# A change to a kernel

A Trainium2 kernel in raw Bass. Each change is traced through the code before it is run; then its result is given, and at the end why.

## The inputs

From the reference program:

~~~python
kernel_name = 'mk_early_fusion_d2_tok_img768_r4_1d703c'
~~~

The reference program's inputs, by name, type and shape:

~~~text
x: float32 [32, 3, 128, 128]
txt: float32 [32, 32, 192]
L0_tok_weight: float32 [192, 3, 16, 16]
L0_tok_move_bias: float32 [3]
L0_attn_Wq: float32 [192, 192]
L0_attn_bq: float32 [192]
L0_attn_Wk: float32 [192, 192]
L0_attn_bk: float32 [192]
L0_attn_Wv: float32 [192, 192]
L0_attn_bv: float32 [192]
L0_attn_Wo: float32 [192, 192]
L0_attn_bo: float32 [192]
L0_ffn_slots: float32 [64, 192]
L0_ffn_scale: float32 [64]
L0_ffn_fc1_weight: float32 [64, 192, 768]
L0_ffn_fc1_bias: float32 [64, 768]
L0_ffn_fc2_weight: float32 [64, 768, 192]
L0_ffn_fc2_bias: float32 [64, 192]
L0_ffn_norm_weight: float32 [192]
L1_attn_Wq: float32 [192, 192]
L1_attn_Wk: float32 [192, 192]
L1_attn_Wv: float32 [192, 192]
L1_ffn_Wr: float32 [192, 8]
L1_ffn_W1: float32 [8, 192, 768]
L1_ffn_b1: float32 [8, 768]
L1_ffn_W2: float32 [8, 768, 192]
L1_ffn_b2: float32 [8, 192]
~~~

## The kernel

This version passes the check below. Parts that the changes do not touch are left out, as marked.

~~~python
from contextlib import ExitStack
import itertools
import math
import numpy as np
import concourse.bass as bass
from concourse import mybir
F32 = mybir.dt.float32
BF16 = mybir.dt.bfloat16
F32R = mybir.dt.float32r
ALU = mybir.AluOpType
ACT = mybir.ActivationFunctionType
AX = mybir.AxisListType
B = 32
T_IMG, T_TXT = 64, 32
T = T_IMG + T_TXT
D = 192
HALF = D // 2
PATCH, CIN = 16, 3
KP = CIN * PATCH * PATCH
KC = KP // 128
NH, DH = 12, 16
HH = NH // 2
HPAD = 32
# ... lines 24 to 26 left out
def slot_rows():
    rows = np.arange(NS)
# ... lines 29 to 33 left out
NS = 64
F = 768
FC = F // 128
GS = 8
NGR = NS // GS
SC = 4
SH = NS // 2
KQ = D // 64
UNIT = 2 * KQ * F
NU = 7
PER = 4
NE = 8
NW1, NW2K = NE * F, NE * D
NW2 = FC * NW2K
# ... lines 48 to 58 stand in the diff
    eng.wait_ge(sem, b * per + per)
def reused(eng, sem, b, depth, per=1):
    if not isinstance(b, int) or b >= depth:
        eng.wait_ge(sem, b * per - (depth - 1) * per)
def steps(eng, n, stages, unroll=UNROLL, depth=UNROLL):
    last = max(lag for _, lag in stages)
    first = -(-(last + depth) // unroll) * unroll
    for t in range(first):
        for stage, lag in stages:
# ... lines 68 to 75 left out
        for stage, lag in stages:
# ... lines 77 to 80 left out
        for stage, lag in stages:
# ... lines 82 to 95 left out
def build(nc, A):
    with ExitStack() as ctx:
        g = Prog(nc)
        def sem(name):
            return ctx.enter_context(nc.semaphore(name))
        def sb(name, shape, dt=F32):
            return ctx.enter_context(nc.sbuf_tensor(name, shape, dt))
# ... lines 103 to 109 stand in the diff
        g.nmr = sb("nmr", [T, B])
        g.lnt = sb("lnt", [T, 4, B])
        g.late = sb("late", [128, 6 * D + 4 * D + T + 2 * NE])
        g.a1 = dict(zip(("wqkv", "cos", "sin", "nsin", "mask", "wr"),
                        carve(g.late, ([HALF, 2, 3 * D], [T, 2 * D], [T, D], [T, D], [T, T], [HALF, 2, NE]))))
        g.s_a1, g.s_means = sem("s_a1"), sem("s_means")
        NF = NU - 2
        assert NW + NW2K == NF * UNIT and 4 * NW2K == B * D
        held = ExitStack()
        g.flat = held.enter_context(nc.sbuf_tensor("flat", [128, NF * UNIT + B * D], F32))
        g.ring = [g.flat[:, u * UNIT:(u + 1) * UNIT] for u in range(NF)]
        g.h = g.flat[0:T, NF * UNIT:].rearrange("p (b d) -> p b d", d=D)
# ... lines 122 to 127 stand in the diff
        with ExitStack() as lists:
            def small(name, shape):
                return lists.enter_context(nc.sbuf_tensor(name, shape, F32))
            with ExitStack() as layer0:
                def small0(name, shape):
                    return layer0.enter_context(nc.sbuf_tensor(name, shape, F32))
# ... lines 134 to 137 left out
                with ExitStack() as weights:
                    def weight(name, shape):
                        return weights.enter_context(nc.sbuf_tensor("a_" + name, shape, F32))
# ... lines 141 to 150 left out
                soft_moe(nc, A, g)
            g.clear_sems()
            held.close()
            expert_weights(nc, g, held)
            g.lg = small("t_lg", [T, B, NE])
            g.colsum = small("t_colsum", [T, NE])
            g.iota, g.padrow = small("iota", [128, 128]), small("padrow", [128, 2])
            g.before, g.tokid = small("before", [T, T]), small("tokid", [T, B])
            g.s_rw = g.phase_sem("s_rw")
            attention1(nc, A, g)
            route(nc, A, g)
        expert_tiles(nc, A, g)
        held.close()
def carve(whole, shapes):
    at = 0
    for rows, *rest in shapes:
        size = math.prod(rest)
        part = whole[0:rows, at:at + size]
        yield part if len(rest) == 1 else part.rearrange("p (a b) -> p a b", a=rest[0]) if len(rest) == 2 else (
            part.rearrange("p (a b c) -> p a b c", a=rest[0], b=rest[1]))
        at += size
def layernorm_scale(eng_v, eng_s, g, s):
    st = g.stats
    mean, half_diff, var, sq = (g.lnt[:, i, :] for i in range(4))
    if eng_v is not None:
        v = eng_v
        v.tensor_tensor(mean, st[:, :, 1], st[:, :, 4], ALU.add).then_inc(s, 1)
        v.tensor_tensor(half_diff, st[:, :, 1], st[:, :, 4], ALU.subtract).then_inc(s, 1)
# ... lines 179 to 192 left out
def expert_weights(nc, g, held):
    def halves(name, shape):
        return held.enter_context(nc.sbuf_tensor("w_" + name, shape, F32R))
    names = ("a", "b", *range(FC))
    size = {n: NW1 if n in ("a", "b") else NW2K for n in names}
# ... lines 198 to 214 stand in the diff
        if gr + 1 < NGR:
            pairs.append((gr + 1, 0))
        pairs.append((gr, 2))
    return [(gr, part + i) for gr, part in pairs for i in range(2)]
ORDER = use_order()
TURN = {unit: u for u, unit in enumerate(ORDER)}
def load_unit(sp, A, g, u):
    gr, part = ORDER[u]
# ... lines 223 to 231 left out
def load_attention0(sp, A, g):
    w = g.a0
    sp.dma_start(w["sl"][:, :], A["slots"]).then_inc(g.s_slw, 16)
    sp.dma_start(w["sl_scale"][:, :], A["slot_scale"].unsqueeze(1)).then_inc(g.s_slw, 16)
    sp.dma_start(g.nw[:, :], A["norm_w"].unsqueeze(0).broadcast_to([T, D])).then_inc(g.s_slw, 16)
# ... lines 237 to 243 left out
def attention0(nc, A, g):
    CH = 4
    NQ = B // CH
    NU_ROWS = 12
    LAG = 5
    LAST = B + LAG + 5
    NTOKI = B * T_IMG
    CHT = 512
    NCH = NTOKI // CHT
    TPC = CHT // 128
    SPC = CHT // T_IMG
    with ExitStack() as ctx:
        def sem(name):
            return g.phase_sem("a_" + name)
        def sb(name, shape, dt=F32):
            return ctx.enter_context(nc.sbuf_tensor("a_" + name, shape, dt))
# ... lines 260 to 264 left out
        last = g.ring[NU - 2]
# ... lines 266 to 294 left out
        s_x = [sem(f"x{c}") for c in range(NCH)]
# ... lines 296 to 300 left out
        s_xn, s_bo, s_xTp, s_xTs, s_qp, s_kp, s_vp, s_qs, s_ks, s_vs = (
            sem(n) for n in ("xn", "bo", "xTp", "xTs", "qp", "kp", "vp", "qs", "ks", "vs"))
        s_sc, s_mx, s_sub, s_exp, s_sum = (sem(n) for n in ("sc", "mx", "sub", "exp", "sum"))
# ... lines 304 to 332 left out
        def wide(small, n):
            return small.unsqueeze(2).broadcast_to([small.shape[0], small.shape[1], n])
# ... lines 335 to 394 left out
            def add_bias(b):
                pool.wait_ge(s_xn, b + 1)
                pool.tensor_tensor(g.h[:, b, :], g.h[:, b, :], bo[:, :], ALU.add).then_inc(s_bo, 1)
# ... lines 398 to 490 left out
                def stage(b):
                    act.wait_ge(s_pTp, b * NG + r + 1)
                    if b >= 1:
                        act.wait_ge(s_oTp, b)
                    act.activation(pT[:, r, :, :], bank_pT(b, r).rearrange("p (h t) -> p h t", t=T), ACT.Copy).then_inc(s_pTs, 1)
# ... lines 496 to 768 left out
            def turn(r):
                def stage(b):
                    if r == 0:
                        pe.wait_ge(s_exp, b + 1)
                    if b == B - 1:
                        pe.wait_ge(s_pTs, b * NG)
                    elif b or r:
                        pe.wait_ge(s_pTs, b * NG + r)
                    for j in range(HG):
                        mm = pe.transpose(bank_pT(b, r)[:, j * T:(j + 1) * T], p[:, b % 2, r * HG + j, :], g.ident[0:T, 0:T])
                    mm.then_inc(s_pTp, 1)
                return stage
# ... lines 781 to 895 left out
        def sb(name, shape, dt=F32):
            return ctx.enter_context(nc.sbuf_tensor("m_" + name, shape, dt))
# ... lines 898 to 900 left out
def slot_ffn(nc, A, g):
    with ExitStack() as ctx:
        def sem(name):
            return g.phase_sem("f_" + name)
        def sb(name, shape, dt=F32):
            return ctx.enter_context(nc.sbuf_tensor("f_" + name, shape, dt))
        NCK = 2 * FC
        N2 = F // 2
        hid = sb("hid", [128, 2, F])
# ... lines 910 to 916 left out
        s_b1, s_b2, s_h1, s_hid_a, s_hid_v, s_hTp, s_hb, s_gelu, s_y2p, s_y2s = (
            sem(n) for n in ("b1", "b2", "h1", "hid_a", "hid_v", "hTp", "hb", "gelu", "y2p", "y2s"))
        b_h = [[g.ps[:, 2 * n + r, 0:N2] for r in range(2)] for n in range(2)]
        b_hT = [g.ps[:, 4 + q, :] for q in range(3)]
        b_y = g.ps[:, 7, 0:2 * D].rearrange("p (m d) -> p m d", m=4)
# ... lines 922 to 974 left out
            def add_bias(gr):
                for q in range(3):
                    v.wait_ge(s_hTp, 3 * gr + q + 1)
                    if gr >= 1:
                        v.wait_ge(s_y2p, 2 * gr)
                    v.tensor_tensor(hT[:, 4 * q:4 * q + 4, :].rearrange("p k (c b) -> p k c b", c=SC),
                                    b_hT[q].rearrange("p (k c b) -> p k c b", k=4, c=SC),
                                    b1[:, gr, 4 * q:4 * q + 4, :].unsqueeze(3).broadcast_to([128, 4, SC, B]),
                                    ALU.add).then_inc(s_hb, 1)
# ... lines 984 to 999 left out
        def _(pe):
# ... lines 1001 to 1004 left out
            def first(gr):
                w1 = [landed(gr, i).rearrange("p (c k f) -> p c k f", c=2, k=KQ) for i in range(2)]
                if gr >= 1:
                    pe.wait_ge(s_hid_a, 2 * gr)
                    pe.wait_ge(s_hid_v, 2 * gr)
                for n in range(2):
                    for k in range(KQ):
                        for c in range(SC):
                            for r in range(2):
                                rows = slice(64 * r, 64 * r + 64)
                                mm = pe.matmul(b_h[n][r][B * c:B * (c + 1), :], g.yT[rows, k, SC * gr + c, :],
                                               w1[c // 2][rows, c % 2, k, n * N2:(n + 1) * N2],
                                               start=(k == 0), stop=(k == KQ - 1), tile_position=(64 * r, B * c))
                    mm.then_inc(s_h1, 1)
            def turn(gr):
                pe.wait_ge(s_hid_a, 2 * gr + 2)
                pe.wait_ge(s_hid_v, 2 * gr + 2)
                for q in range(3):
                    if gr >= 1:
                        pe.wait_ge(s_hb, 3 * (gr - 1) + q + 1)
                    for m in range(4):
                        r, k = (4 * q + m) // FC, (4 * q + m) % FC
                        mm = pe.transpose(b_hT[q][:, 128 * m:128 * (m + 1)], hid[:, r, 128 * k:128 * (k + 1)], g.ident[:, :])
                    mm.then_inc(s_hTp, 1)
            def second(gr):
                for r in range(2):
                    w2 = landed(gr, 2 + r).rearrange("p (c k d) -> p c k d", c=SC, k=FC)
                    pe.wait_ge(s_gelu, 3 * gr + 2 + r)
                    if gr >= 1:
                        pe.wait_ge(s_y2s, gr)
                    for j in range(2):
                        for k in range(FC):
                            for quad in range(4):
                                c, half = 2 * j + quad % 2, quad // 2
                                mm = pe.matmul(b_y[32 * quad:32 * quad + 32, 2 * r + j, :],
                                               hT[:, FC * r + k, B * c:B * (c + 1)],
                                               w2[:, c, k, half * HALF:(half + 1) * HALF], start=(k == 0),
                                               stop=(k == FC - 1), tile_position=(0, 32 * quad))
                    mm.then_inc(s_y2p, 1)
# ... lines 1044 to 1051 left out
            for part, bank in enumerate(b_mean):
                at = 2 * D * part
# ... lines 1054 to 1056 left out
def attention1(nc, A, g):
    with ExitStack() as ctx:
        def sem(name):
            return g.phase_sem("b_" + name)
        def sb(name, shape, dt=F32):
            return ctx.enter_context(nc.sbuf_tensor("b_" + name, shape, dt))
# ... lines 1063 to 1074 left out
        s_keep, s_hTp, s_hTs, s_gp, s_gs, s_ones = (
            sem(n) for n in ("keep", "hTp", "hTs", "gp", "gs", "ones"))
        (s_xTp, s_xTs, s_qk, s_v, s_vs, s_ra, s_rot, s_rTp, s_rTs, s_sc, s_msk, s_mx, s_nm, s_exp, s_rs,
         s_pTp, s_pTs, s_o, s_res, s_st, s_ln) = (sem(n) for n in (
             "xTp", "xTs", "qk", "v", "vs", "ra", "rot", "rTp", "rTs", "sc", "msk", "mx", "nm", "exp", "rs",
             "pTp", "pTs", "o", "res", "st", "ln"))
        b_x = g.ps[0:HALF, 0, 0:2 * T].rearrange("p (k t) -> p k t", k=2)
# ... lines 1082 to 1087 left out
        b_hT = g.ps[0:HALF, 7, 0:2 * T].rearrange("p (k t) -> p k t", k=2)
# ... lines 1089 to 1093 left out
        PART = 8
        s_cmm, s_cres, s_cst, s_lnv, s_lnl, s_lnr, s_csp, s_css, s_wc = (
            sem(n) for n in ("cmm", "cres", "cst", "lnv", "lnl", "lnr", "csp", "css", "wc"))
        block = ctx.enter_context(nc.Block())
        @block.sync
        def _(sp):
            sp.wait_ge(s_cmm, B)
            sp.dma_start(g.iota[:, :], A["iota"]).then_inc(g.s_rw, 16)
            sp.dma_start(g.padrow[:, :], A["padrow"]).then_inc(g.s_rw, 16)
# ... lines 1103 to 1108 stand in the diff
                v.wait_ge(s_cmm, b + 1)
                two = g.h[:, b, :].rearrange("p (two d) -> p two d", two=2)
                v.tensor_tensor(two, g.ps[0:T, 2 * (b % NB):2 * (b % NB) + 2, 0:HALF], two, ALU.add).then_inc(s_cres, 1)
# ... lines 1112 to 1114 left out
            def variance(c):
                part = slice(c * PART, (c + 1) * PART)
# ... lines 1117 to 1119 left out
                v.tensor_tensor(half_diff, st[:, :, 1], st[:, :, 4], ALU.subtract).then_inc(s_lnv, 1)
# ... lines 1121 to 1126 left out
            def rotate(b, i):
# ... lines 1128 to 1132 left out
                scale = g.rstd[:, bass.ds(b, 1)]
# ... lines 1134 to 1174 left out
        def _(pool):
# ... lines 1176 to 1187 left out
            def split_low(b, i):
                n = b - SPLIT_AT
                if 0 <= n < len(g.pieces):
                    _, full, hi, lo = g.pieces[n]
# ... lines 1192 to 1251 left out
        def _(pe):
            for b in range(B):
                if b >= NB:
                    pe.wait_ge(s_cres, b - NB + 1)
                for half in range(2):
                    rows = slice(NS * half, NS * half + NS)
# ... lines 1258 to 1298 left out
            def turn_h(b, i):
# ... lines 1300 to 1304 left out
                mm.then_inc(s_hTp, 1)
# ... lines 1306 to 1320 left out
def route(nc, A, g):
    with ExitStack() as ctx:
        def sem(name):
            return g.phase_sem("r1_" + name)
        def sb(name, shape, dt=F32):
            return ctx.enter_context(nc.sbuf_tensor("r1_" + name, shape, dt))
        iota, padrow, before, tokid = g.iota, g.padrow, g.before, g.tokid
        ones = sb("ones", [T, 256])
        m = sb("m", [T, 2, B])
# ... lines 1330 to 1336 stand in the diff
        place = sb("place", [T, 2, B])
        tile = sb("tile", [T, 2, B])
        row = sb("row", [T, 2, B])
        NP = 8
        PART = NPAIR // NP
        b1s = sb("b1s", [128, NE * F // 128])
        b1_hi = sb("b1_hi", [128, NE * F // 128], F32R)
        b1_lo = sb("b1_lo", [128, NE * F // 128], F32R)
        s_b1, s_b1h, s_b1l = sem("b1"), sem("b1h"), sem("b1l")
        ohp = sb("ohp", [T, 2, PART, 128], F32R)
# ... lines 1347 to 1353 stand in the diff
        MAGIC = 1.5 * 2 ** 23
        b_intra = g.ps[0:T, 0, 0:256].rearrange("p (e b) -> p e b", e=NE)
        b_cnt = g.ps[0:T, 1, 0:256].rearrange("p (e b) -> p e b", e=NE)
        b_list = g.ps[:, 2, 0:4 * NTILES].rearrange("p (c n) -> p c n", c=4)
        block = ctx.enter_context(nc.Block())
        @block.sync
        def _(sp):
            sp.dma_start(A["out"][0:NTOK, :].rearrange("(b t) d -> t b d", t=T), g.h[:, :, :]).then_inc(s_h, 16)
            sp.dma_start(b1s[:, :], A["moe_b1"].rearrange("e (q f) -> (e q) f", f=NE * F // 128)).then_inc(s_b1, 16)
            sp.wait_ge(s_zero, 1)
            sp.dma_start(A["out"][NTOK:NTOK + 128, :], zero[:, 0:D]).then_inc(s_tab, 16)
            sp.dma_start(A["xtab"][NTOK:NTOK + 128, :], zero[:, :]).then_inc(s_tab, 16)
            rows = A["xtab"][0:NTOK, :].rearrange("(b t) d -> t b d", t=T)
            for q in range(4):
                sp.wait_ge(s_norm, (q + 1) * B // 4)
                part = slice(q * B // 4, (q + 1) * B // 4)
                sp.dma_start(rows[:, part, 0:D], g.h[:, part, :]).then_inc(s_tab, 16)
                sp.dma_start(rows[:, part, D:DX], g.h[:, part, 2 * 64:D]).then_inc(s_tab, 16)
            sp.wait_ge(s_tab, 10 * 16)
            sp.wait_ge(g.s_b1r, 32)
        @block.gpsimd
        def _(pool):
            pool.memset(ones[:, :], 1.0).then_inc(s_ones, 1)
            pool.memset(zero[:, :], 0.0).then_inc(s_zero, 1)
# ... lines 1378 to 1387 stand in the diff
                pool.wait_ge(s_occ, q + 1)
                occ = info[:, q % 2, :, 0, :].bitcast(F32)
                cols = slice(PART * (q % half), PART * (q % half) + PART)
                pool.tensor_tensor(info[:, q % 2, :, 1, :], occ, tokid[:, cols].unsqueeze(2).broadcast_to([T, PART, NTILES]),
                                   ALU.mult).then_inc(s_info, 1)
                pool.tensor_tensor(info[:, q % 2, :, 3, :], occ, c_lo[:, q // half, cols].bitcast(F32).unsqueeze(
                    2).broadcast_to([T, PART, NTILES]), ALU.mult).then_inc(s_info, 1)
        @block.scalar
        def _(act):
# ... lines 1397 to 1399 left out
            act.activation(b1_hi[:, :], b1s[:, :], ACT.Copy).then_inc(s_b1h, 1)
            act.wait_ge(s_h, 16)
            with act.Fori(0, B // UNROLL) as j:
                for i in range(UNROLL):
                    hb = g.h[:, bass.ds(j * UNROLL + i, 1), :]
                    act.activation(hb, hb, ACT.Identity, scale=g.rstd[:, bass.ds(j * UNROLL + i, 1)],
                                   bias=g.nmr[:, bass.ds(j * UNROLL + i, 1)]).then_inc(s_norm, 1)
            act.wait_ge(s_tab, 10 * 16)
            for _, full, hi, _ in g.late_pieces:
                act.activation(hi, full, ACT.Copy).then_inc(g.s_hi, 1)
        @block.vector
        def _(v):
            done = [0]
            def link(ins):
                done[0] += 1
                ins.then_inc(s_v, 1)
                v.wait_ge(s_v, done[0])
            def wide(x, n):
                return x.unsqueeze(2).broadcast_to([x.shape[0], x.shape[1], n])
# ... lines 1419 to 1434 left out
            v.tensor_tensor(ex[:, :], m[:, 1, :], m[:, 0, :], ALU.subtract).then_inc(s_d, 1)
# ... lines 1436 to 1444 left out
            upto_, n_, tiles, ctiles, shift = (e8[:, i, :] for i in range(5))
            start = e8[:, 5, :]
            link(v.tensor_copy(upto_, cum[:, :, B - 1]))
# ... lines 1448 to 1459 stand in the diff
            for k in range(2):
                link(v.tensor_tensor(key[:, :, :], pos[:, :, :].rearrange("p e b -> p b e"), oh[:, k, :, :], ALU.mult))
                link(v.tensor_reduce(place[:, k, :], key[:, :, :], AX.X, ALU.add))
# ... lines 1463 to 1469 left out
            v.tensor_tensor(c_lo[:, :, :], c[:, :, :], c_hi[:, :, :].bitcast(F32), ALU.subtract).then_inc(s_clo, 1)
            for q in range(NP):
                cols = slice(PART * q, PART * q + PART)
                if q >= 2:
                    v.wait_ge(s_part, q - 1)
                v.tensor_tensor(info[:, q % 2, :, 0, :], iota[0:T, 0:NTILES].unsqueeze(1).broadcast_to([T, PART, NTILES]),
                                wide(flat(tile)[:, cols], NTILES), ALU.is_equal).then_inc(s_occ, 1)
                v.tensor_tensor(ohp[:, q % 2, :, :], iota[0:T, :].unsqueeze(1).broadcast_to([T, PART, 128]),
                                wide(flat(row)[:, cols], 128), ALU.is_equal).then_inc(s_ohp, 1)
# ... lines 1479 to 1486 stand in the diff
            link(v.tensor_copy(lst[:, 0, :], b_list[:, 0, :]))
            link(v.scalar_tensor_tensor(lst[:, 1, :], lst[:, 0, :], padrow[:, 1:2], b_list[:, 1, :], ALU.mult, ALU.add))
            link(v.tensor_scalar(g.idx[:, :], lst[:, 1, :], padrow[:, 0:1], None, ALU.add))
            link(v.tensor_copy(g.cw[:, :], b_list[:, 2, :]))
            link(v.tensor_tensor(g.cw[:, :], b_list[:, 3, :], g.cw[:, :], ALU.add))
        @block.tensor
        def _(pe):
            pe.wait_ge(s_both, 1)
# ... lines 1495 to 1497 left out
            for q in range(NP):
                pe.wait_ge(s_ohp, 2 * q + 2)
                pe.wait_ge(s_info, 2 * q + 2)
                for j in range(PART):
                    mm = pe.matmul(b_list, ohp[:, q % 2, j, :], info[:, q % 2, j, :, :], start=(q == 0 and j == 0),
                                   stop=(q == NP - 1 and j == PART - 1))
                mm.then_inc(s_list if q == NP - 1 else s_part, 1)
def expert_tiles(nc, A, g):
    with ExitStack() as ctx:
        def sem(name):
# ... lines 1508 to 1548 stand in the diff
                if t == NX - 1:
                    for n in on_pool:
# ... lines 1551 to 1585 stand in the diff
                v.wait_ge(g.s_hi, n_early + n + 1)
                _, full, hi, lo = g.late_pieces[n]
                v.tensor_tensor(lo, full, hi.bitcast(F32), ALU.subtract).then_inc(s_lo_v, 1)
# ... lines 1589 to 1670 stand in the diff
    xs = np.zeros_like(x)
    xs[:, :, 1:, 1:] = x[:, :, :-1, :-1]
# ... lines 1673 to 1676 left out
    q = {
# ... lines 1678 to 1680 left out
        "tok_move": np.tile(a["L0_tok_move_bias"], KP // CIN).reshape(KC, 128).T,
# ... lines 1682 to 1689 left out
    rows = slot_rows()
# ... lines 1691 to 1703 left out
    q["causal"] = np.where(np.tril(np.ones((T, T), bool)), 0.0, -1e30).astype(np.float32)
    q["a1_wqkv"] = np.concatenate([a["L1_attn_Wq"], a["L1_attn_Wk"], a["L1_attn_Wv"]], 1)
    q.update({"moe_wr": a["L1_ffn_Wr"], "moe_b1": a["L1_ffn_b1"], "moe_b2": a["L1_ffn_b2"]})
    w1, w2 = a["L1_ffn_W1"].transpose(1, 0, 2).reshape(D, NW1), a["L1_ffn_W2"]
    q["moe_w"] = np.concatenate([w1[:128], np.concatenate([w1[128:], w1[128:]], 0),
                                 w2.reshape(NE, FC, 128, D).transpose(2, 1, 0, 3).reshape(128, NW2)], 1)
    q["iota"] = np.tile(np.arange(128, dtype=np.float32), (128, 1))
    pad = NTOK + np.arange(128, dtype=np.float32)
    q["padrow"] = np.stack([pad, -pad], 1)
    q["before"] = np.triu(np.ones((T, T), np.float32), 1)
    q["tokid"] = (np.arange(T)[:, None] + T * np.arange(B)[None, :]).astype(np.float32)
    wo = np.zeros((2, HG, 2, DH, D), np.float32)
    heads = a["L0_attn_Wo"].reshape(NH, DH, D)
    for r in range(NG):
        for s in range(HG):
            wo[r // 2, s, r % 2] = heads[head_at(r, s)]
    q["a0_wo"] = wo.reshape(2 * 128, D)
    return {k: np.ascontiguousarray(v) for k, v in q.items()}
def declare(nc, arrays):
    A = {k: nc.dram_tensor(f"in_{k}", v.shape, mybir.dt.from_np(v.dtype), kind="ExternalInput").ap()
# ... lines 1724 to 1729 stand in the diff
    from concourse.bass_utils import run_bass_kernel_spmd as run
    arrays = lay_out(inputs)
# ... lines 1732 to 1735 left out
~~~

## The check

Each version is built for the chip and then run in the instruction-level simulator with its race detector on. The run must end, and the outputs must be finite and agree with the reference within bounds. A version can fail by a data race, a semaphore race, a deadlock, NaN or inf, wrong values, a read of memory that it has not written, or a refusal by the build. The simulator fills memory that was never written with NaN and refuses most reads of bytes that still belong to an earlier tile. The race detector takes semaphore waits and drains, with what follows from them, as order. Queue order serves between TensorE's matmuls and transposes, except in the row-tile case below; on another engine it does not order a compute instruction's write after an earlier compute instruction's read, whatever the distance. It also counts as data races, when nothing orders them, two engines on one PSUM bank and 32-partition quadrant, reads included; two matmuls from different row tiles of one tiling mode into one bank and quadrant; and two Pool instructions in which different Q7 cores both read or both write the same 16 partitions, the cores being counted from each operand's start partition. A wait on an engine's compute instruction covers its earlier compute instructions. Most reads of SBUF or PSUM bytes last written under another tensor's name are refused, padding included.

## Change 1, to the kernel above

~~~diff
--- before.py
+++ after.py
@@ -48,11 +48,14 @@
 NW = 2 * NW1 + NW2
 PIECE = F
 DX = 4 * 64
-NTILES = 55
+MT = 256
+NWB = 4
+NTB = 31
+NTILES = 2 * NTB
 NTOK = B * T
 NX = 4
 NPAIR = 2 * B
-assert NTILES >= (2 * NTOK + NE * 127) // 128 and UNIT == SC * FC * D
+assert NTB >= (2 * NTOK + NE * (MT - 1)) // MT and UNIT == SC * FC * D
 EPS = 1e-5
 UNROLL = 4
 def item(eng, sem, b, per=1):
@@ -103,7 +106,7 @@
         g.ident = sb("ident", [128, 128])
         g.idx = sb("idx", [128, NTILES], mybir.dt.uint32)
         g.cw = sb("cw", [128, NTILES])
-        g.te = sb("te", [128, NTILES], mybir.dt.int32)
+        g.te = sb("te", [128, NTB], mybir.dt.int32)
         g.s_const = sem("s_const")
         g.stats = sb("stats", [T, B, 6])
         g.rstd = sb("rstd", [T, B])
@@ -122,6 +125,8 @@
         g.s_e, g.s_hi, g.s_lo, g.s_top, g.s_b1r = (sem(n) for n in ("s_e", "s_hi", "s_lo", "s_top", "s_b1r"))
         g.s_x = [sem(f"s_x{i}") for i in range(NX)]
         g.s_add = sem("s_add")
+        g.s_w1d = sem("s_w1d")
+        g.s_w1 = [sem(f"s_w1_{i}") for i in range(NWB)]
         g.s_ring = [sem(f"s_ring{i}") for i in range(NU)]
         psum = ctx.enter_context(nc.psum_tensor("psum", [128, 8, 512], F32))
         g.ps = psum
@@ -198,17 +203,17 @@
     full = {n: g.flat[:, at:at + size[n]] for n, at in zip(names, itertools.accumulate(size.values(), initial=0))}
     lo = {n: halves(f"lo_{n}", [128, size[n]])[:, :] for n in ("a", "b")}
     pairs = halves("pairs", [128, 2, FC, NW2K])
-    hi = {n: halves(f"hi_{n}", [128, size[n]])[:, :] for n in ("a", "b")}
+    last = halves("hi_ab", [128, 2 * NW1])
+    hi = {n: last[:, i * NW1:(i + 1) * NW1] for i, n in enumerate(("a", "b"))}
+    g.w1_buf = [last[:, i * 4 * F:(i + 1) * 4 * F].rearrange("p (m f) -> p m f", m=4) for i in range(NWB)]
     for k in range(FC):
         lo[k], hi[k] = pairs[:, 0, k, :], pairs[:, 1, k, :]
-    g.w_lo = {n: lo[n].rearrange("p (e f) -> p e f", e=NE) for n in ("a", "b")}
-    g.w_hi = {n: hi[n].rearrange("p (e f) -> p e f", e=NE) for n in ("a", "b")}
+    g.w1_parts = [part.rearrange("p (e f) -> p e f", e=NE) for part in (lo["a"], hi["a"], lo["b"], hi["b"])]
     g.w_pairs = pairs[:, :, :, :].rearrange("p two k (e d) -> p two k e d", e=NE)
     def pieces(some):
         return [(n == "b", *(w[n][:, c:c + PIECE] for w in (full, hi, lo))) for n in some for c in range(0, size[n], PIECE)]
     g.pieces = pieces(("b", "a", 0, FC - 1))
     g.late_pieces = pieces(range(1, FC - 1))
-    g.b1_rows = hi["b"][64:66, :]
 def use_order():
     pairs = [(0, 0)]
     for gr in range(NGR):
@@ -1103,6 +1108,16 @@
             sp.dma_start(g.before[:, :], A["before"]).then_inc(g.s_rw, 16)
             sp.dma_start(g.tokid[:, :], A["tokid"]).then_inc(g.s_rw, 16)
             sp.dma_start(g.flat[:, 0:NW], A["moe_w"]).then_inc(g.s_e, 16)
+            for first, (low, high) in ((2, (2, 3)), (0, (0, 1))):
+                done = NE if first else 2 * NE
+                sp.wait_ge(g.s_hi, done)
+                sp.wait_ge(g.s_lo, done)
+                if first:
+                    sp.wait_ge(g.s_top, NE)
+                for m in (low, high):
+                    for rows in ((slice(0, 64), slice(66, 128)) if m == 3 else (slice(0, 128),)):
+                        sp.dma_start(A["w1tab"][:, rows, m * F:(m + 1) * F].rearrange("e p f -> p e f"),
+                                     g.w1_parts[m][rows, :, :].bitcast(F32)).then_inc(g.s_w1d, 16)
         @block.vector
         def _(v):
             def add_slots(b):
@@ -1330,7 +1345,7 @@
         ex = sb("ex", [T, B])
         c = sb("c", [T, 2, B])
         key, oh, both, cnt, cum, zero, tef, lst = carve(g.late, (
-            [T, B, NE], [T, 2, B, NE], [T, B, NE], [T, NE, B], [T, NE, B], [128, DX], [T, NTILES], [128, 2, NTILES]))
+            [T, B, NE], [T, 2, B, NE], [T, B, NE], [T, NE, B], [T, NE, B], [128, DX], [T, NTB], [128, 2, NTILES]))
         lg2 = cum[:, :, :].rearrange("p e b -> p (e b)").rearrange("p (b e) -> p b e", e=NE)
         pos = cum
         e8 = sb("e8", [T, 6, NE])
@@ -1347,7 +1362,7 @@
         info = sb("info", [T, 2, PART, 4, NTILES], F32R)
         c_hi = sb("c_hi", [T, 2, B], F32R)
         c_lo = sb("c_lo", [T, 2, B], F32R)
-        tge = sb("tge", [T, NTILES, NE])
+        tge = key[:, 0:NTB, :]
         s_h, s_zero, s_norm, s_tab = (sem(n) for n in ("h", "zero", "norm", "tab"))
         s_ones, s_v, s_d, s_ex, s_both, s_pre, s_occ, s_info, s_ohp, s_part, s_chi, s_clo, s_list = (
             sem(n) for n in ("ones", "v", "d", "ex", "both", "pre", "occ", "info", "ohp", "part", "chi", "clo", "list"))
@@ -1378,10 +1393,9 @@
             pool.wait_ge(s_b1h, 1)
             pool.tensor_tensor(b1_lo[:, :], b1s[:, :], b1_hi[:, :].bitcast(F32), ALU.subtract).then_inc(s_b1l, 1)
             pool.wait_ge(s_b1l, 1)
-            pool.wait_ge(g.s_lo, len(g.pieces))
-            pool.wait_ge(g.s_top, sum(p[0] for p in g.pieces))
             for i, row in enumerate((b1_hi, b1_lo)):
-                pool.dma_start(g.b1_rows[i:i + 1, :].rearrange("a (p f) -> a p f", p=128), row[:, :]).then_inc(g.s_b1r, 16)
+                pool.dma_start(A["w1tab"][:, 64 + i, 3 * F:4 * F].rearrange("e (q f) -> e q f", q=16),
+                               row[:, :].bitcast(F32)).then_inc(g.s_b1r, 16)
             pool.wait_ge(s_clo, 1)
             half = NP // 2
             for q in range(NP):
@@ -1448,12 +1462,12 @@
             link(v.memset(start, 0.0))
             link(v.tensor_copy(e8[:, 5, 1:NE], e8[:, 0, 0:NE - 1]))
             link(v.tensor_tensor(n_, upto_, start, ALU.subtract))
-            link(v.tensor_scalar(tiles, n_, 1.0 / 128, 127.0 / 128 - 0.5 + 1.0 / 256, ALU.mult, ALU.add))
+            link(v.tensor_scalar(tiles, n_, 1.0 / MT, (MT - 1.0) / MT - 0.5 + 0.5 / MT, ALU.mult, ALU.add))
             link(v.tensor_scalar(tiles, tiles, MAGIC, None, ALU.add))
             link(v.tensor_scalar(tiles, tiles, -MAGIC, None, ALU.add))
             link(v.tensor_tensor_scan(ctiles, ones[:, 0:NE], tiles, 0.0, ALU.mult, ALU.add))
             link(v.tensor_tensor(shift, ctiles, tiles, ALU.subtract))
-            link(v.scalar_tensor_tensor(shift, shift, 128.0, start, ALU.mult, ALU.subtract))
+            link(v.scalar_tensor_tensor(shift, shift, float(MT), start, ALU.mult, ALU.subtract))
             link(v.tensor_tensor(pos[:, :, :], cum[:, :, :], cnt[:, :, :], ALU.subtract))
             link(v.tensor_tensor(pos[:, :, :], b_intra, pos[:, :, :], ALU.add))
             link(v.tensor_tensor(pos[:, :, :], pos[:, :, :], wide(shift, B), ALU.add))
@@ -1479,8 +1493,8 @@
                 v.wait_ge(s_occ, q + 1)
                 v.tensor_tensor(info[:, q % 2, :, 2, :], info[:, q % 2, :, 0, :].bitcast(F32),
                                 wide(flat(c_hi)[:, cols].bitcast(F32), NTILES), ALU.mult).then_inc(s_ohp, 1)
-            link(v.tensor_tensor(tge[:, :, :], wide(iota[0:T, 0:NTILES], NE),
-                                 ctiles.unsqueeze(1).broadcast_to([T, NTILES, NE]), ALU.is_ge))
+            link(v.tensor_tensor(tge[:, :, :], wide(iota[0:T, 0:NTB], NE),
+                                 ctiles.unsqueeze(1).broadcast_to([T, NTB, NE]), ALU.is_ge))
             link(v.tensor_reduce(tef[:, :], tge[:, :, :], AX.X, ALU.add))
             link(v.tensor_scalar(g.te[0:T, :], tef[:, :], float(NE - 1), None, ALU.min))
             v.wait_ge(s_list, 1)
@@ -1508,41 +1522,50 @@
             return g.phase_sem("x_" + name)
         def sb(name, shape, dt=F32):
             return ctx.enter_context(nc.sbuf_tensor("x_" + name, shape, dt))
-        N2 = F // 2
-        xg = sb("xg", [128, NX, DX])
-        one = sb("one", [128, 128])
-        x_hi = sb("x_hi", [128, 2, 128], F32R)
-        x_lo = sb("x_lo", [128, 2, 128], F32R)
-        hid = sb("hid", [128, F])
-        h_hi = sb("h_hi", [128, FC, 128], F32R)
-        h_lo = sb("h_lo", [128, FC, 128], F32R)
+        NF1 = 3
+        NYS = 4
+        BEHIND = 10
+        xg, ys = carve(g.late, ([128, NX, DX], [128, NYS, D]))
+        one = sb("one", [128, 256])
+        x_hi = sb("x_hi", [128, 2, 2, MT], F32R)
+        x_lo = sb("x_lo", [128, 2, 2, MT], F32R)
+        h_hi = sb("h_hi", [128, FC, MT], F32R)
+        h_lo = sb("h_lo", [128, FC, MT], F32R)
         b2 = sb("b2", [128, NE, D])
-        ys = sb("ys", [128, 2, D])
-        (s_b2, s_mem, s_one, s_lo_v, s_sum, s_xTp, s_xh, s_xl, s_h1, s_r0, s_r1, s_hTp, s_hh, s_hl, s_y, s_ya, s_ys) = (
-            sem(n) for n in ("b2", "mem", "one", "lo_v", "sum", "xTp", "xh", "xl", "h1", "r0", "r1", "hTp", "hh", "hl", "y", "ya",
-                             "ys"))
+        (s_b2, s_mem, s_one, s_lo_v, s_sum, s_xTp, s_xh, s_xl, s_h1, s_hh, s_hl, s_y, s_ya, s_ys) = (
+            sem(n) for n in ("b2", "mem", "one", "lo_v", "sum", "xTp", "xh", "xl", "h1", "hh", "hl", "y", "ya", "ys"))
         s_x, s_add = g.s_x, g.s_add
-        b_x = g.ps[:, 0, 0:256].rearrange("p (k t) -> p k t", k=2)
-        b_h = [g.ps[:, 1 + n, 0:N2] for n in range(2)]
-        b_hT = [g.ps[:, 3 + n, 0:3 * 128].rearrange("p (k t) -> p k t", k=3) for n in range(2)]
-        b_y = [g.ps[:, 5 + i, 0:2 * D].rearrange("p (two d) -> p two d", two=2) for i in range(2)]
+        b_x = g.ps[:, 0, 0:2 * MT].rearrange("p (k t) -> p k t", k=2)
+        b_f = [g.ps[:, 1 + n, 0:MT] for n in range(NF1)]
+        b_y = [[g.ps[:, 4 + 2 * i + half, 0:2 * D].rearrange("p (two d) -> p two d", two=2) for half in range(2)]
+               for i in range(2)]
         n_early = len(g.pieces)
         on_pool = [n for n in range(len(g.late_pieces)) if n % 2 == 1]
         on_vector = [n for n in range(len(g.late_pieces)) if n % 2 == 0]
         block = ctx.enter_context(nc.Block())
         @block.sync
         def _(sp):
-            sp.dma_start(b2[:, :, :], A["moe_b2"].unsqueeze(0).broadcast_to([128, NE, D])).then_inc(s_b2, 16)
+            sp.wait_ge(g.s_w1d, 5 * 16)
+            sp.wait_ge(g.s_b1r, 32)
+            for i in range(NTB):
+                e = sp.value_load(g.te[0:1, i:i + 1], min_val=0, max_val=NE - 1)
+                if i >= NWB:
+                    sp.wait_ge(s_h1, (i - NWB + 1) * FC)
+                sp.dma_start(g.w1_buf[i % NWB].bitcast(F32), A["w1tab"][bass.ds(e, 1), :, :].rearrange("a p (m f) -> p (a m) f", m=4)
+                             ).then_inc(g.s_w1[i % NWB], 16)
+                if i == 0:
+                    sp.dma_start(b2[:, :, :], A["moe_b2"].unsqueeze(0).broadcast_to([128, NE, D])).then_inc(s_b2, 16)
         @block.gpsimd
         def _(pool):
             pool.memset(one[:, :], 1.0).then_inc(s_mem, 1)
             pool.wait_ge(s_mem, 1)
-            pool.tensor_copy(x_lo[64:128, 1, :], one[64:128, :]).then_inc(s_one, 1)
-            pool.wait_ge(s_one, 1)
-            for t in range(NTILES + 4):
+            for n in range(2):
+                pool.tensor_copy(x_lo[64:128, n, 1, :], one[64:128, :]).then_inc(s_one, 1)
+                pool.wait_ge(s_one, n + 1)
+            for t in range(NTILES + BEHIND):
                 if t < NTILES:
                     if t >= NX:
-                        pool.wait_ge(s_xTp, t - NX + 1)
+                        pool.wait_ge(s_xTp, (t - NX) // 2 + 1)
                     pool.indirect_dma_start(out=xg[:, t % NX, :], out_offset=None, in_=A["xtab"][:, :],
                                             in_offset=bass.IndirectOffsetOnAxis(ap=g.idx[:, t:t + 1], axis=0)
                                             ).then_inc(s_x[t % NX], 16)
@@ -1551,35 +1574,36 @@
                         pool.wait_ge(g.s_hi, n_early + n + 1)
                         _, full, hi, lo = g.late_pieces[n]
                         pool.tensor_tensor(lo, full, hi.bitcast(F32), ALU.subtract).then_inc(g.s_lo, 1)
-                i = t - 4
+                i = t - BEHIND
                 if i >= 0:
                     pool.wait_ge(s_ys, i + 1)
-                    if i >= 1:
-                        pool.wait_ge(s_add, 16 * i)
+                    if i >= 2:
+                        pool.wait_ge(s_add, 32 * (i // 2))
                     pool.indirect_dma_start(out=A["out"][:, :],
                                             out_offset=bass.IndirectOffsetOnAxis(ap=g.idx[:, i:i + 1], axis=0),
-                                            in_=ys[:, i % 2, :], in_offset=None, compute_op=ALU.add).then_inc(s_add, 16)
+                                            in_=ys[:, i % NYS, :], in_offset=None, compute_op=ALU.add).then_inc(s_add, 16)
             pool.wait_ge(s_add, 16 * NTILES)
         @block.scalar
         def _(act):
             def x_copy(i, u):
                 item(act, s_xTp, i)
-                reused(act, s_h1, i, 1, 2)
-                act.activation(x_hi[:, :, :], b_x, ACT.Copy).then_inc(s_xh, 1)
-            def relu(i, u):
-                reused(act, s_hTp, i, 1, 2)
-                act.wait_ge(s_h1, i * 2 + 1)
-                act.activation(hid[:, 0:N2], b_h[0], ACT.Relu).then_inc(s_r0, 1)
-            def turn_copy(i, u):
-                reused(act, s_y, i, 1)
-                for n in range(2):
-                    act.wait_ge(s_hTp, i * 2 + n + 1)
-                    act.activation(h_hi[:, 3 * n:3 * n + 3, :], b_hT[n], ACT.Copy).then_inc(s_hh, 1)
-            def weigh(i, u):
-                item(act, s_ya, i)
-                act.activation(ys[:, u % 2, :], ys[:, u % 2, :], ACT.Copy,
-                               scale=g.cw[:, bass.ds(i, 1)]).then_inc(s_ys, 1)
-            steps(act, NTILES, [(relu, 1), (x_copy, 0), (turn_copy, 1), (weigh, 2)])
+                reused(act, s_h1, i, 2, FC)
+                act.activation(x_hi[:, u % 2, :, :], b_x, ACT.Copy).then_inc(s_xh, 1)
+            def relu(k):
+                def stage(i, u):
+                    act.wait_ge(s_h1, i * FC + k + 1)
+                    if not isinstance(i, int) or i >= 1:
+                        act.wait_ge(s_y, i * FC + (k + 1 - FC))
+                    act.activation(h_hi[:, k, :], b_f[k % NF1], ACT.Relu).then_inc(s_hh, 1)
+                return stage
+            def weigh(half):
+                def stage(i, u):
+                    act.wait_ge(s_ya, i * 2 + half + 1)
+                    out = ys[:, (2 * u + half) % NYS, :]
+                    act.activation(out, out, ACT.Copy, scale=g.cw[:, bass.ds(i * 2 + half, 1)]).then_inc(s_ys, 1)
+                return stage
+            steps(act, NTB, [(relu(0), 1), (relu(1), 1), (x_copy, 0), (weigh(0), 3), (relu(2), 1), (weigh(1), 3),
+                             (relu(3), 1), (relu(4), 1), (relu(5), 1)])
         @block.vector
         def _(v):
             for n in on_vector:
@@ -1589,82 +1613,89 @@
             v.wait_ge(s_b2, 16)
             def x_rest(i, u):
                 item(v, s_xh, i)
-                v.tensor_tensor(x_lo[:, 0, :], b_x[:, 0, :], x_hi[:, 0, :].bitcast(F32), ALU.subtract)
-                v.tensor_tensor(x_lo[0:64, 1, :], b_x[0:64, 1, :], x_hi[0:64, 1, :].bitcast(F32),
+                v.tensor_tensor(x_lo[:, u % 2, 0, :], b_x[:, 0, :], x_hi[:, u % 2, 0, :].bitcast(F32), ALU.subtract)
+                v.tensor_tensor(x_lo[0:64, u % 2, 1, :], b_x[0:64, 1, :], x_hi[0:64, u % 2, 1, :].bitcast(F32),
                                 ALU.subtract).then_inc(s_xl, 1)
-            def relu(i, u):
-                reused(v, s_hTp, i, 1, 2)
-                v.wait_ge(s_h1, i * 2 + 2)
-                v.tensor_scalar(hid[:, N2:F], b_h[1], 0.0, None, ALU.max).then_inc(s_r1, 1)
-            def turn_rest(i, u):
-                for n in range(2):
-                    v.wait_ge(s_hh, i * 2 + n + 1)
-                    v.tensor_tensor(h_lo[:, 3 * n:3 * n + 3, :], b_hT[n], h_hi[:, 3 * n:3 * n + 3, :].bitcast(F32),
-                                    ALU.subtract).then_inc(s_hl, 1)
-            def add_bias(i, u):
-                e = v.value_load(g.te[0:1, bass.ds(i, 1)], min_val=0, max_val=NE - 1)
-                item(v, s_y, i)
-                if not isinstance(i, int) or i >= 2:
-                    v.wait_ge(s_add, i * 16 - 16)
-                v.tensor_tensor(ys[:, u % 2, :].unsqueeze(1), b_y[u % 2][:, 0, :].unsqueeze(1), b2[:, bass.ds(e, 1), :],
-                                ALU.add).then_inc(s_sum, 1)
-                item(v, s_sum, i)
-                v.tensor_tensor(ys[:, u % 2, :], b_y[u % 2][:, 1, :], ys[:, u % 2, :], ALU.add).then_inc(s_ya, 1)
-            steps(v, NTILES, [(relu, 1), (x_rest, 0), (turn_rest, 1), (add_bias, 2)])
+            def relu_rest(k):
+                def stage(i, u):
+                    v.wait_ge(s_hh, i * FC + k + 1)
+                    v.scalar_tensor_tensor(h_lo[:, k, :], b_f[k % NF1], 0.0, h_hi[:, k, :].bitcast(F32),
+                                           ALU.max, ALU.subtract).then_inc(s_hl, 1)
+                return stage
+            def add_bias(half):
+                def stage(i, u):
+                    e = v.value_load(g.te[0:1, bass.ds(i, 1)], min_val=0, max_val=NE - 1)
+                    item(v, s_y, i, FC)
+                    if not isinstance(i, int) or i >= 2:
+                        v.wait_ge(s_add, i * 32 - 32)
+                    out, bank = ys[:, (2 * u + half) % NYS, :], b_y[u % 2][half]
+                    v.tensor_tensor(out.unsqueeze(1), bank[:, 0, :].unsqueeze(1), b2[:, bass.ds(e, 1), :],
+                                    ALU.add).then_inc(s_sum, 1)
+                    v.wait_ge(s_sum, i * 2 + half + 1)
+                    v.tensor_tensor(out, bank[:, 1, :], out, ALU.add).then_inc(s_ya, 1)
+                return stage
+            steps(v, NTB, [(add_bias(0), 3), (relu_rest(0), 1), (relu_rest(1), 1), (x_rest, 0), (add_bias(1), 3),
+                           (relu_rest(2), 1), (relu_rest(3), 1), (relu_rest(4), 1), (relu_rest(5), 1)])
         @block.tensor
         def _(pe):
-            pe.wait_ge(s_one, 1)
-            pe.wait_ge(g.s_lo, n_early)
-            pe.wait_ge(g.s_b1r, 32)
+            pe.wait_ge(s_one, 2)
             regs = [pe.alloc_register(f"tile_expert{u}") for u in range(UNROLL)]
             def pick(i, u):
                 pe.reg_load(regs[u], g.te[0:1, bass.ds(i, 1)])
             def expert(u):
                 return pe.snap(regs[u], min_val=0, max_val=NE - 1)
-            def weights(w, rows, e, cols):
-                return w[0:rows, bass.ds(e, 1), cols].rearrange("p a f -> p (a f)")
             def transpose_x(i, u):
-                if isinstance(i, int):
-                    pe.wait_ge(s_x[u], 16 * (i // NX + 1))
-                else:
-                    pe.wait_ge(s_x[u], (i - u) * (16 // NX) + 16)
+                at = 2 * (u % 2)
+                for half in range(2):
+                    if isinstance(i, int):
+                        pe.wait_ge(s_x[at + half], 16 * (i // 2 + 1))
+                    else:
+                        pe.wait_ge(s_x[at + half], (i - u) * 8 + (16 * (u // 2) + 16))
                 reused(pe, s_xl, i, 1)
                 for k in range(2):
-                    mm = pe.transpose(b_x[:, k, :], xg[:, u, k * 128:(k + 1) * 128], g.ident[:, :])
+                    for half in range(2):
+                        mm = pe.transpose(b_x[:, k, 128 * half:128 * half + 128], xg[:, at + half, k * 128:(k + 1) * 128],
+                                          g.ident[:, :])
                 mm.then_inc(s_xTp, 1)
-            def first(i, u):
-                e = expert(u)
-                item(pe, s_xl, i)
-                terms = ((x_hi, 0, g.w_lo["a"], 128), (x_hi, 0, g.w_hi["a"], 128), (x_lo, 0, g.w_hi["a"], 128),
-                         (x_hi, 1, g.w_lo["b"], 128), (x_lo, 1, g.w_hi["b"], 66))
-                for n in range(2):
-                    for m, (x, k, w, rows) in enumerate(terms):
-                        mm = pe.matmul(b_h[n], x[0:rows, k, :], weights(w, rows, e, slice(n * N2, (n + 1) * N2)),
+            def first(k):
+                def stage(i, u):
+                    w = g.w1_buf[u % NWB]
+                    cols = slice(128 * k, 128 * k + 128)
+                    if k == 0:
+                        item(pe, s_xl, i)
+                        if isinstance(i, int):
+                            pe.wait_ge(g.s_w1[i % NWB], 16 * (i // NWB + 1))
+                        else:
+                            pe.wait_ge(g.s_w1[u % NWB], (i - u) * (16 // NWB) + 16)
+                    if not isinstance(i, int) or i * FC + k >= NF1:
+                        pe.wait_ge(s_hl, i * FC + (k + 1 - NF1))
+                    terms = ((x_hi, 0, 0, 128), (x_hi, 0, 1, 128), (x_lo, 0, 1, 128), (x_hi, 1, 2, 128), (x_lo, 1, 3, 66))
+                    for m, (x, c, part, rows) in enumerate(terms):
+                        mm = pe.matmul(b_f[k % NF1], w[0:rows, part, cols], x[0:rows, u % 2, c, :],
                                        start=(m == 0), stop=(m == len(terms) - 1))
                     mm.then_inc(s_h1, 1)
-            def turn(i, u):
-                item(pe, s_r0, i)
-                item(pe, s_r1, i)
-                reused(pe, s_hl, i, 1, 2)
-                for n in range(2):
-                    for k in range(3):
-                        c = 3 * n + k
-                        mm = pe.transpose(b_hT[n][:, k, :], hid[:, c * 128:(c + 1) * 128], g.ident[:, :])
-                    mm.then_inc(s_hTp, 1)
-            def second(i, u):
-                if isinstance(i, int) and i == 0:
-                    pe.wait_ge(g.s_lo, n_early + len(on_pool))
-                    pe.wait_ge(s_lo_v, len(on_vector))
-                e = expert(u)
-                reused(pe, s_ya, i, 2)
-                for k in range(FC):
-                    pe.wait_ge(s_hl, i * 2 + k // 3 + 1)
-                    pe.matmul(b_y[u % 2], h_hi[:, k, :], g.w_pairs[:, :, k, bass.ds(e, 1), :].rearrange("p two a d -> p two (a d)"),
-                              start=(k == 0), stop=False)
-                    mm = pe.matmul(b_y[u % 2][:, 1, :], h_lo[:, k, :], g.w_pairs[:, 1, k, bass.ds(e, 1), :].rearrange(
-                        "p a d -> p (a d)"), start=False, stop=(k == FC - 1))
-                mm.then_inc(s_y, 1)
-            steps(pe, NTILES, [(pick, 0), (transpose_x, 0), (second, 2), (turn, 1), (first, 0)])
+                return stage
+            def second(k):
+                def stage(i, u):
+                    if isinstance(i, int) and i == 0 and k == 0:
+                        pe.wait_ge(g.s_lo, n_early + len(on_pool))
+                        pe.wait_ge(s_lo_v, len(on_vector))
+                    e = expert(u)
+                    if k == 0:
+                        reused(pe, s_ya, i, 2, 2)
+                    pe.wait_ge(s_hl, i * FC + k + 1)
+                    for half in range(2):
+                        part, bank = slice(128 * half, 128 * half + 128), b_y[u % 2][half]
+                        pe.matmul(bank, h_hi[:, k, part],
+                                  g.w_pairs[:, :, k, bass.ds(e, 1), :].rearrange("p two a d -> p two (a d)"),
+                                  start=(k == 0), stop=False)
+                        mm = pe.matmul(bank[:, 1, :], h_lo[:, k, part], g.w_pairs[:, 1, k, bass.ds(e, 1), :].rearrange(
+                            "p a d -> p (a d)"), start=False, stop=(k == FC - 1))
+                    mm.then_inc(s_y, 1)
+                return stage
+            steps(pe, NTB, [(pick, 0), (first(0), 1), (second(0), 2), (first(1), 1), (second(1), 2), (transpose_x, 0),
+                            (first(2), 1), (second(2), 2), (first(3), 1), (second(3), 2), (first(4), 1), (second(4), 2),
+                            (first(5), 1), (second(5), 2)])
 def lay_out(i):
     a = {k: np.asarray(v) for k, v in i.items()}
     x = a["x"]
@@ -1724,6 +1755,7 @@
          for k, v in arrays.items()}
     A["out"] = nc.dram_tensor("out_h", (NTOK + 128, D), F32, kind="ExternalOutput").ap()
     A["xtab"] = nc.dram_tensor("xtab", (NTOK + 128, DX), F32, kind="Internal").ap()
+    A["w1tab"] = nc.dram_tensor("w1tab", (NE, 128, 4 * F), F32, kind="Internal").ap()
     return A
 def kernel(**inputs):
     import concourse.bacc as bacc
~~~

### Trace

1. Hunks, in order.
- Constants: MT=256, NWB=4, NTB=31, NTILES=62; new assert.
- `g.te` shrinks to [128, 31].
- New semaphores `s_w1d`, `s_w1[0..3]`.
- `expert_weights`: hi a and hi b become halves of one tensor `w_hi_ab`, also viewed as four `g.w1_buf`; `g.w1_parts` added; `g.b1_rows` removed.
- `attention1` sync: five stores of the split W1 into DRAM `w1tab`.
- `route`: `tef` shrinks, `lst` grows, `tge` aliases `key`; `info` and `b_list` grow with NTILES; bias rows go to `w1tab`; tile counts use MT.
- `expert_tiles`: `xg`, `ys` carved from `g.late`; x and h at width 256; banks 0, 1-3, 4-7; all five engine streams rewritten.
- `declare`: `w1tab` (8, 128, 3072).

2. Constants. (6144 + 8·255)//256 = 31, so the assert holds. `b_list` has 4·62 = 248 columns, inside one bank. 2·NW1 = 12288 = 4·3072, so the buffers fill `last` exactly. `g.late` is 1152+768+96+16 = 2032 wide; the route carve takes 256+512+256+256+256+256+31+124 = 1947, and the expert carve 1024+768 = 1792. Both fit.

3. SBUF space. In `route`, `info` grows by 2·8·4·7·4 = 1792 bytes and the `tge` tile of 55·8·4 = 1760 bytes is removed; `idx`, `cw` add 56, `te` drops 96. Net change is about zero. In `expert_tiles` the old tiles took 4096+512+2048+3072+6144+6144+1536 = 23552 bytes; the new take 1024+8192+12288+6144 = 27648. `route` holds `info` (15872), `ohp` (8192) and `lists` tiles at its peak, more than the growth here.

4. Stores in `attention1`. Pieces are ordered b (0-7), a (8-15). For `first=2`, done=8 on `s_hi`, `s_lo`, `s_top` covers the b pieces; for `first=0`, done=16 covers a. The increments are in lines left out. DMAs: m=2 one, m=3 two, m=0 and m=1 one each, five in all, matching `sp.wait_ge(g.s_w1d, 5 * 16)`. Rows 64-65 of column block 3 come from the two pool DMAs, counted by `s_b1r` 32. Is all of `w1tab[e]` written before the load? 128 rows × 4 blocks are covered. Whether hi b rows 66-127 are written in SBUF is decided in left-out lines; `hi` spans 128 rows in `pieces`.

5. Bias DMA. Destination [8, 16, 48] elements, source [128, 48]: partition e·16+q, as `b1s` was loaded. Both sides are F32 after bitcast, so no cast. The two removed waits guarded SBUF rows of hi b; the new target is DRAM rows that no other store names.

6. `tge` over `key`. The last read of `key` is a linked `tensor_reduce`, so vector has waited on it before `tge` is written. `carve` gives views of one tensor `late`, so the name is unchanged. `xg` covers the old `key`/`oh`/`both`, `ys` covers `cnt`/`cum`/`zero`; all belong to the previous block, and `sp.wait_ge(s_tab, 160)` completes the reads of `zero`.

7. `w1_buf` reuse. The first load overwrites hi a after `s_w1d` reaches 80, so the stores have read it. Load i≥4 waits `s_h1 ≥ (i-3)·6`, which means tile i-4 has finished all six `first` stages. TensorE waits 16·(i//4+1) on its slot semaphore; in the loop (i-u)·4+16 gives, for i=9, u=1, 48 = 16·3. One DMA is in flight per slot semaphore, as the Trainium skill, "DMA: Bandwidth & Descriptors", requires. The data already holds split values; the F32R view is read by the matmul only.

8. x path. Tile i uses slots 2(i%2)+half, gathers t=2i+half. Tile 5 half 1: t=11, slot 3, count 16·3; loop form (5-1)·8+16·0+16 = 48. Tile 6: 4·8+16+16 = 64 = 16·(12//4+1). Gather t=11 waits `s_xTp ≥ 4`, so tile 3, the last reader of slot 3, is transposed. `x_copy(i)` waits `s_h1 ≥ 6i-6`: tile i-2 has finished with `x_hi[i%2]`; `x_rest` follows through `s_xh`. Bank 0: scalar, then vector via `s_xh`, then TensorE via `s_xl ≥ i`.

9. Banks 1-3. `first(k)` waits `s_hl ≥ 6i+k-2`, the vector read three chunks back on the same bank, itself after the scalar read via `s_hh`. `relu(k)` waits `s_y ≥ 6(i-1)+k+1`, so `second(k)` of tile i-1 has read `h_hi[k]`; `relu_rest` inherits this for `h_lo[k]`. Output is [128 f, 256 tokens], one accumulation group per bank; row 64-65 ones multiply the bias rows.

10. Banks 4-7. `second(0)` of tile i waits `s_ya ≥ 2i-2`, both halves of tile i-2. `add_bias` waits `s_y ≥ 6i+6`. Each half has its own bank, so `start` at k=0 clears no other group.

11. Deadlock? At step t TensorE runs `first(0)` of t-1, needing `s_hl` chunk 3 of t-2, produced in vector step t-1. `second(0)` of t-2 needs `s_ya ≥ 2(t-2)-2`, tile t-4, done in vector step t-1. Vector `add_bias(0)` of t-3 needs `second(5)` from TensorE step t-1. `relu(k)` of t-1 waits `second(k)` of t-2, which directly follows `first(k)` and needs only older `s_hl`. `x_rest(t)` needs `transpose_x(t)`, placed after `first(1)`, whose waits are old. `add_bias` of tile i needs scatters up to 2i-3, issued at pool step 2i+7, after gathers to t=2i+7 (tile i+3), which wait on the transpose of tile i+1, TensorE step i+1, well before step i+3. Conversely, the gather for tile j at step 2j+1 follows scatter 2j-10 (tile j-5), weighed in scalar step j-2, ahead of the transpose at step j. No cycle.

12. Scatters on `s_add`. Scatter i waits 32·(i//2), then is issued; 2m and 2m+1 are in flight together. The skill page above warns that a shared semaphore can be filled by a later DMA. Can 32m be met by mixed increments? Scatter 2m is issued only after the count reaches 32m, and 2m+1 after it, so at that wait exactly 2m DMAs exist. For odd i the wait repeats a value already reached. Vector's `s_add ≥ 32i-32` for tile i: increments beyond it come from pair i-1, issued only after pool itself saw 32(i-1), so the value is reached by the first 2i-2 scatters only. That covers tile i-2, the reader of `ys` slots 2i%4. Closed.

13. Two accumulating scatters at once on `out`: do they overlap? Both halves of one 256-tile belong to one expert, so real tokens are distinct. Padding rows: `idx` = occupancy·(−pad) + token + pad, so an empty row p points at NTOK+p. If both halves have row p empty, both add into `out[NTOK+p]` with nothing between them. An expert with count mod 256 in 1..127 leaves its second half wholly empty and its first half partly empty: rows shared. Trailing tiles: 6144 pairs need at least 24 tiles; all 31 are used only at almost maximal padding, which itself produces shared empty rows. So some pair shares pad rows. The old wait `16 * i` serialised these; the same page says an accumulating DMA beside another access of the same bytes needs the earlier semaphore. Scatter 2m+1 waits only 32m, which excludes scatter 2m.

14. Weighing. Build, counts, banks and values trace clean; left-out lines decide the splits. The unordered read-modify-writes of the pad rows of `out` in DRAM, step 13, occur on every schedule. They do not alter real tokens, so the outcome rests on the detector tracking indirect destinations. The forecast is a data race between the paired scatters.

Verdict before the run: it fails with a data race (chance of passing: 35 in 100).

### Result

The version failed with a data race.

~~~text
RaceCondition: Single-core race (core 0)
READ(out_h) without proper synchronization with prior op WRITE(out_h) that updates s_add to 80, but this READ only waited on s_add >= 64. Both are SDMA packets (numbered per (queue, engine) ring, over the whole run, in the order their producers registered them): prior is packet #21 on SWDGE queue 0 (qPoolDynamic) engine 6; current is packet #23 on SWDGE queue 0 (qPoolDynamic) engine 6: same ring (engine 6), but no packet from #21 up to (not including) #23 carries DMB, and a bit on the later packet itself orders nothing before it. Remedy: DMB on the earlier packet (or one between them) if the p [cut]
Prior Instruction I-10721 :  PL DMACopy out=[dt.float32@out_h_set:[[192, 3200], [1, 192]]] in=[dt.float32@late_set+1024:[[2032, 128], [1, 192]], dt.uint32@idx_set+4:[[62, 128], [1, 1]], R[Pool_last_index_10719]] queue=qPoolDynamic mode=Copy oob_is_err=True cce_op=AluOpType.add single_packet=False ant_dge_precooked=False  update:S[s_add]+=16
Current Instruction I-10730 :  PL DMACopy out=[dt.float32@out_h_set:[[192, 3200], [1, 192]]] in=[dt.float32@late_set+1216:[[2032, 128], [1, 192]], dt.uint32@idx_set+5:[[62, 128], [1, 1]], R[Pool_last_index_10728]] queue=qPoolDynamic mode=Copy oob_is_err=True cce_op=AluOpType.add single_packet=False ant_dge_precooked=False  update:S[s_add]+=16
~~~

## Trying a fix

Step 13 found it. The prior is scatter 4 (`idx_set+4`), which raises `s_add` to 80; the current is scatter 5 (`idx_set+5`), whose wait is 32·(5//2) = 64. The remedy text is cut. The repair must make every scatter wait for the preceding one, at `16 * i`.

~~~diff
--- before.py
+++ after.py
@@ -1578,6 +1578,6 @@
                 if i >= 0:
                     pool.wait_ge(s_ys, i + 1)
-                    if i >= 2:
-                        pool.wait_ge(s_add, 32 * (i // 2))
+                    if i >= 1:
+                        pool.wait_ge(s_add, 16 * i)
                     pool.indirect_dma_start(out=A["out"][:, :],
                                             out_offset=bass.IndirectOffsetOnAxis(ap=g.idx[:, i:i + 1], axis=0),
~~~

Scatter 5 now waits for 80, the full count after scatter 4, so no two accumulating writes to `out_h` overlap. Only one scatter is in flight, and the vector's waits for multiples of 32 stay reachable. The wait concerns scatters already issued, so it adds no cycle. The remaining risk is a hidden fault after tile 2: in the symbolic loop, in the tail of `steps`, or in the final values. Chance of passing: 88 in 100.

The patched version passed the check.

The pass confirms that order between paired scatters cures the fault. "must make every scatter wait" is too strong: scatter 2m already waited for all earlier ones, so only scatter 2m+1 lacked a wait, and disjoint padding rows would also do. The patch gives up the overlap of the two scatters of a pair, also where both halves are full, and keeps the rest of the change. The patched version was not run on a chip.

## Why change 1 failed

The rule comes from the Trainium skill, "DMA: Bandwidth & Descriptors": an accumulating DMA beside another access of the same bytes must wait for the earlier one's semaphore, and a shared ring does not order the later read after the earlier write. Before the change, `pool.wait_ge(s_add, 16 * i)` protected these lines.

On a chip an addition could be lost, but an empty row has `g.cw` zero, so zero is added to zero: only the checker objects (not run).

The trace in hindsight. Step 13 decides the case and holds. The run bears on the doubt of step 14: the first pairs, with the same missing wait, went unreported and scatter 5 was the one named, so the detector likely resolves indirect destinations by row. Step 3 left the space total open; the build accepted it. Step 4 rested on left-out increments of `s_hi`, `s_lo`, `s_top`; step 6 on no later read of `key` in left-out lines; steps 7, 8 and 11 on the left-out body of `steps`. The patched version passed with all of these as they were. The trace named no second fault.

To carry over. When a change loosens the wait between an accumulating DMA, direct or indirect, and another access so that both can be in flight together, list the bytes that each touches, padding rows included, and keep the wait unless they are disjoint.
